# DLRM tower: new slot order with repeated table slots in the padding, a shorter list of pair copies, and a reordered step schedule with layer 1 of the third tile split

A Trainium2 kernel in raw Bass, reviewed for correctness before it was run.

## The reference

~~~python
import numpy as np
import jax
import jax.numpy as jnp
def _softmax(x, axis=-1):
    return jax.nn.softmax(x, axis=axis)
def _gelu(x):
    return jax.nn.gelu(x, approximate=True)
def _silu(x):
    return jax.nn.silu(x)
def _sigmoid(x):
    return jax.nn.sigmoid(x)
def _layernorm(x, axis=-1, eps=1e-05):
    m = jnp.mean(x, axis=axis, keepdims=True)
    v = jnp.var(x, axis=axis, keepdims=True)
    return (x - m) / jnp.sqrt(v + eps)
def _scatter_add(tgt, idx, src, axis=0):
    return tgt.at[idx].add(src)
def _segment_sum(src, seg, n):
    return jax.ops.segment_sum(src, seg, n)
kernel_name = 'mk_dlrm_tower_d1_rec_r8_502266'
def setup_inputs(seed: int=0):
    np.random.seed(seed)
    _w = jnp.asarray
    def _rec_inputs():
        import jax
        import jax.numpy as jnp
        _tk = jax.random.key(seed)
        ids = jnp.stack([jax.random.randint(jax.random.fold_in(_tk, 200 + f), (512,), 0, v, jnp.int32) for f, v in enumerate([1000, 12500, 1250, 1000, 1000, 1000, 125000, 1000, 1250, 12500, 1250, 1000, 12500, 12500, 12500, 1000, 12500, 1000, 1000, 1000, 12500, 1000, 1250, 1250, 1250, 1250])], axis=1)
        tbl_0 = 0.05 * jax.random.normal(jax.random.fold_in(_tk, 500 + 0), (1000, 128), jnp.float32)
        tbl_1 = 0.05 * jax.random.normal(jax.random.fold_in(_tk, 500 + 1), (12500, 128), jnp.float32)
        tbl_2 = 0.05 * jax.random.normal(jax.random.fold_in(_tk, 500 + 2), (1250, 128), jnp.float32)
        tbl_3 = 0.05 * jax.random.normal(jax.random.fold_in(_tk, 500 + 3), (1000, 128), jnp.float32)
        tbl_4 = 0.05 * jax.random.normal(jax.random.fold_in(_tk, 500 + 4), (1000, 128), jnp.float32)
        tbl_5 = 0.05 * jax.random.normal(jax.random.fold_in(_tk, 500 + 5), (1000, 128), jnp.float32)
        tbl_6 = 0.05 * jax.random.normal(jax.random.fold_in(_tk, 500 + 6), (125000, 128), jnp.float32)
        tbl_7 = 0.05 * jax.random.normal(jax.random.fold_in(_tk, 500 + 7), (1000, 128), jnp.float32)
        tbl_8 = 0.05 * jax.random.normal(jax.random.fold_in(_tk, 500 + 8), (1250, 128), jnp.float32)
        tbl_9 = 0.05 * jax.random.normal(jax.random.fold_in(_tk, 500 + 9), (12500, 128), jnp.float32)
        tbl_10 = 0.05 * jax.random.normal(jax.random.fold_in(_tk, 500 + 10), (1250, 128), jnp.float32)
        tbl_11 = 0.05 * jax.random.normal(jax.random.fold_in(_tk, 500 + 11), (1000, 128), jnp.float32)
        tbl_12 = 0.05 * jax.random.normal(jax.random.fold_in(_tk, 500 + 12), (12500, 128), jnp.float32)
        tbl_13 = 0.05 * jax.random.normal(jax.random.fold_in(_tk, 500 + 13), (12500, 128), jnp.float32)
        tbl_14 = 0.05 * jax.random.normal(jax.random.fold_in(_tk, 500 + 14), (12500, 128), jnp.float32)
        tbl_15 = 0.05 * jax.random.normal(jax.random.fold_in(_tk, 500 + 15), (1000, 128), jnp.float32)
        tbl_16 = 0.05 * jax.random.normal(jax.random.fold_in(_tk, 500 + 16), (12500, 128), jnp.float32)
        tbl_17 = 0.05 * jax.random.normal(jax.random.fold_in(_tk, 500 + 17), (1000, 128), jnp.float32)
        tbl_18 = 0.05 * jax.random.normal(jax.random.fold_in(_tk, 500 + 18), (1000, 128), jnp.float32)
        tbl_19 = 0.05 * jax.random.normal(jax.random.fold_in(_tk, 500 + 19), (1000, 128), jnp.float32)
        tbl_20 = 0.05 * jax.random.normal(jax.random.fold_in(_tk, 500 + 20), (12500, 128), jnp.float32)
        tbl_21 = 0.05 * jax.random.normal(jax.random.fold_in(_tk, 500 + 21), (1000, 128), jnp.float32)
        tbl_22 = 0.05 * jax.random.normal(jax.random.fold_in(_tk, 500 + 22), (1250, 128), jnp.float32)
        tbl_23 = 0.05 * jax.random.normal(jax.random.fold_in(_tk, 500 + 23), (1250, 128), jnp.float32)
        tbl_24 = 0.05 * jax.random.normal(jax.random.fold_in(_tk, 500 + 24), (1250, 128), jnp.float32)
        tbl_25 = 0.05 * jax.random.normal(jax.random.fold_in(_tk, 500 + 25), (1250, 128), jnp.float32)
        _rk = jax.random.fold_in(_tk, 7)
        r_dense_features = -0.000520686 + 1.00062 * jax.random.normal(jax.random.fold_in(_rk, 101), (512, 128), jnp.float32)
        W_top1 = 0.0405887 * jax.random.normal(jax.random.fold_in(_tk, 801), (607, 512), jnp.float32)
        W_top2 = 0.0441942 * jax.random.normal(jax.random.fold_in(_tk, 802), (512, 256), jnp.float32)
        W_top3 = 0.0625 * jax.random.normal(jax.random.fold_in(_tk, 803), (256, 1), jnp.float32)
        b_top1 = jnp.zeros((512,), jnp.float32)
        b_top2 = jnp.zeros((256,), jnp.float32)
        return (r_dense_features, ids, tbl_0, tbl_1, tbl_2, tbl_3, tbl_4, tbl_5, tbl_6, tbl_7, tbl_8, tbl_9, tbl_10, tbl_11, tbl_12, tbl_13, tbl_14, tbl_15, tbl_16, tbl_17, tbl_18, tbl_19, tbl_20, tbl_21, tbl_22, tbl_23, tbl_24, tbl_25, W_top1, b_top1, W_top2, b_top2, W_top3)
    r_dense_features, ids, tbl_0, tbl_1, tbl_2, tbl_3, tbl_4, tbl_5, tbl_6, tbl_7, tbl_8, tbl_9, tbl_10, tbl_11, tbl_12, tbl_13, tbl_14, tbl_15, tbl_16, tbl_17, tbl_18, tbl_19, tbl_20, tbl_21, tbl_22, tbl_23, tbl_24, tbl_25, W_top1, b_top1, W_top2, b_top2, W_top3 = _rec_inputs()
    def _L0_rec_setup():
        import jax, jax.numpy as jnp
        import numpy as np
        B, F, D = (2048, 26, 128)
        key = jax.random.key(seed)
        k1, k2 = jax.random.split(key)
        dense_features = jax.random.normal(k1, (B, D), dtype=jnp.float32)
        sparse_values = jax.random.normal(k2, (B, F, D), dtype=jnp.float32)
        return {'dense_features': dense_features, 'sparse_values': sparse_values}
    _L0_rec_all = _L0_rec_setup()
    _L0_rec_in = {k: v for k, v in _L0_rec_all.items() if k in ()}
    del _L0_rec_all
    return {'r_dense_features': r_dense_features, 'ids': ids, 'tbl_0': tbl_0, 'tbl_1': tbl_1, 'tbl_2': tbl_2, 'tbl_3': tbl_3, 'tbl_4': tbl_4, 'tbl_5': tbl_5, 'tbl_6': tbl_6, 'tbl_7': tbl_7, 'tbl_8': tbl_8, 'tbl_9': tbl_9, 'tbl_10': tbl_10, 'tbl_11': tbl_11, 'tbl_12': tbl_12, 'tbl_13': tbl_13, 'tbl_14': tbl_14, 'tbl_15': tbl_15, 'tbl_16': tbl_16, 'tbl_17': tbl_17, 'tbl_18': tbl_18, 'tbl_19': tbl_19, 'tbl_20': tbl_20, 'tbl_21': tbl_21, 'tbl_22': tbl_22, 'tbl_23': tbl_23, 'tbl_24': tbl_24, 'tbl_25': tbl_25, 'W_top1': W_top1, 'b_top1': b_top1, 'W_top2': W_top2, 'b_top2': b_top2, 'W_top3': W_top3}
def reference(r_dense_features, ids, tbl_0, tbl_1, tbl_2, tbl_3, tbl_4, tbl_5, tbl_6, tbl_7, tbl_8, tbl_9, tbl_10, tbl_11, tbl_12, tbl_13, tbl_14, tbl_15, tbl_16, tbl_17, tbl_18, tbl_19, tbl_20, tbl_21, tbl_22, tbl_23, tbl_24, tbl_25, W_top1, b_top1, W_top2, b_top2, W_top3):
    import jax
    import jax.numpy as jnp
    def _L0_rec_ref(dense_features, sparse_values):
        import jax, jax.numpy as jnp
        import numpy as np
        B, F, D = (2048, 26, 128)
        sd = jnp.einsum('bfd,bd->bf', sparse_values, dense_features)
        ss = jnp.einsum('bfd,bgd->bfg', sparse_values, sparse_values)
        iu, ju = jnp.triu_indices(F, k=1)
        pairs = ss[:, iu, ju]
        return jnp.concatenate([dense_features, sd, pairs], axis=1)
    e = jnp.stack([tbl_0[ids[:, 0]], tbl_1[ids[:, 1]], tbl_2[ids[:, 2]], tbl_3[ids[:, 3]], tbl_4[ids[:, 4]], tbl_5[ids[:, 5]], tbl_6[ids[:, 6]], tbl_7[ids[:, 7]], tbl_8[ids[:, 8]], tbl_9[ids[:, 9]], tbl_10[ids[:, 10]], tbl_11[ids[:, 11]], tbl_12[ids[:, 12]], tbl_13[ids[:, 13]], tbl_14[ids[:, 14]], tbl_15[ids[:, 15]], tbl_16[ids[:, 16]], tbl_17[ids[:, 17]], tbl_18[ids[:, 18]], tbl_19[ids[:, 19]], tbl_20[ids[:, 20]], tbl_21[ids[:, 21]], tbl_22[ids[:, 22]], tbl_23[ids[:, 23]], tbl_24[ids[:, 24]], tbl_25[ids[:, 25]]], axis=1)
    z = _L0_rec_ref(r_dense_features, e)
    z = z.reshape(z.shape[0], -1)
    h = jnp.concatenate([z, r_dense_features], axis=1)
    h = jnp.maximum(h @ W_top1 + b_top1, 0.0)
    h = jnp.maximum(h @ W_top2 + b_top2, 0.0)
    y = h @ W_top3
    return y
_drawn_inputs = setup_inputs
def setup_inputs(seed=0):
    import zlib
    import numpy as np
    out = dict(_drawn_inputs(seed))
    spreads = {'b_top1': (0.0, 0.1), 'b_top2': (0.0, 0.1)}
    factors = {}
    for name, (base, spread) in spreads.items():
        noise = np.random.default_rng([zlib.crc32(name.encode()), seed]).standard_normal(out[name].shape)
        drawn = base * np.exp(spread * noise) if base else spread * noise
        out[name] = jnp.asarray(drawn.astype(out[name].dtype))
    for name, factor in factors.items():
        out[name] = (out[name] * factor).astype(out[name].dtype)
    return out
~~~

## The kernel before

This version passed the check below.

~~~python
import itertools
from contextlib import ExitStack
import concourse.bass as bass
from concourse import mybir
BATCH = 512
FEATURES = 26
DIM = 128
TILE = 128
TILES = BATCH // TILE
HIDDEN1 = 512
HIDDEN2 = 256
SLOT_PITCH = 32
ONEHOT_TABLES = [0, 3, 4, 2, 5, 7, 11, 15, 17, 18, 19, 21]
ONEHOT_ROWS = [1250 if f in (2, 8, 10, 22, 23, 24, 25) else 1000 for f in ONEHOT_TABLES]
ROW_PARTS = 125
CHUNKS = [rows // ROW_PARTS for rows in ONEHOT_ROWS]
ROW_PIECES = [(0, 112), (112, ROW_PARTS)]
ID_ROWS = 32
IDS_AHEAD = 3
STAGES = 3
TABLE_BUFFERS = STAGES
STAGE_CHUNKS = [max(CHUNKS[s::STAGES]) for s in range(STAGES)]
ID_BUFFERS = 3
SLOTS = FEATURES + 1
GATHERED_TABLES = [f for f in range(FEATURES) if f not in ONEHOT_TABLES]
N_ONEHOT = len(ONEHOT_TABLES)
N_GATHERED = len(GATHERED_TABLES)
DENSE_SLOT = N_ONEHOT
FIRST_GATHERED_SLOT = N_ONEHOT + 1
SLOT_FEATURE = ONEHOT_TABLES + [FEATURES] + GATHERED_TABLES
PAIR_CHUNKS = 4
BIAS_ROW = SLOTS
FULL_COPIES = [(0, 0, 4, 1), (1, 0, 23, 1), (2, 0, 8, 1), (3, 0, 0, 1)]
PAIR_COPIES = [(q, c, a, step, PAIR_CHUNKS, SLOTS if q == 0 else SLOT_PITCH) for q, c, a, step in FULL_COPIES]
PAIR_COPIES += [(1, 0, 8, 1, 4, 12), (2, 0, 19, 3, 1, 23), (0, 0, 16, 1, 3, 18), (2, 1, 20, 1, 3, 22)]
PAIR_COPIES += [(3, 0, 12, 1, 4, 16), (2, 0, 3, 1, 4, 8), (0, 0, 0, 2, 2, 3)]
def dlrm_tower(nc, gather_ids, onehot_ids, spread, tables, dense_t, w_pairs, w_dense, small, w2, identity,
               out):
    F32, I32 = mybir.dt.float32, mybir.dt.int32
    F16, F32R = mybir.dt.float16, mybir.dt.float32r
    ALU, ACT = mybir.AluOpType, mybir.ActivationFunctionType
    BATCH_T = 4
    BATCHES = -(-N_GATHERED // BATCH_T)
    BATCH_SIZE = [min(BATCH_T, N_GATHERED - BATCH_T * b) for b in range(BATCHES)]
    QUARTER = TILE // 4
    GATHERS_AHEAD, GATHERS_PER_TABLE = 4, 3
    LATER_GATHERS = GATHERS_AHEAD + GATHERS_PER_TABLE * (N_ONEHOT + 1)
    HELD_BY_DOTS = {37: 1, 44: 2, 51: 3}
    WARMING = 29
    WARMING_BETWEEN = 6
    CHUNKS1 = HIDDEN1 // 128
    CHUNKS2 = HIDDEN2 // 128
    ctx = ExitStack()
    with ctx:
        def sb(name, shape, dt=F32):
            return ctx.enter_context(nc.sbuf_tensor(name, shape, dt))
        def pb(name, shape):
            return ctx.enter_context(nc.psum_tensor(name, shape, F32))
        def sem(name):
            return ctx.enter_context(nc.semaphore(name))
        gather_idx = sb("gather_idx", [128, TILES, N_GATHERED], I32)
        rows = sb("rows", [128, 2, N_GATHERED, DIM])
        embT = sb("embT", [128, BATCH, SLOT_PITCH])
        pairs = sb("pairs", [128, 2, PAIR_CHUNKS, TILE])
        ident = sb("ident", [128, 128])
        ids_i = sb("ids_i", [ID_ROWS, BATCH], I32)
        ids_f = sb("ids_f", [128, BATCH], F16)
        spread_f = sb("spread_f", [128, N_ONEHOT * ROW_PARTS], F16)
        ids_h = sb("ids_h", [ROW_PARTS, ID_BUFFERS, BATCH], F16)
        warmed = sb("warmed", [128, 128], F16)
        zeros = sb("zeros", [128, 128], F16)
        table = [sb(f"table{i}", [ROW_PARTS, n, DIM]) for i, n in enumerate(STAGE_CHUNKS)]
        high = [sb(f"high{i}", [ROW_PARTS, n, DIM], F32R) for i, n in enumerate(STAGE_CHUNKS)]
        low = [sb(f"low{i}", [ROW_PARTS, n, DIM], F32R) for i, n in enumerate(STAGE_CHUNKS)]
        onehot = [sb(f"onehot{i}", [ROW_PARTS, n, BATCH], F32R) for i, n in enumerate(STAGE_CHUNKS)]
        denseT = sb("denseT", [128, BATCH])
        wp = sb("wp", [128, PAIR_CHUNKS, HIDDEN1])
        wd = sb("wd", [128, 2, HIDDEN1])
        w2s = sb("w2s", [128, CHUNKS1, HIDDEN2])
        smalls = sb("smalls", [128, 2 * CHUNKS2])
        b2s, w3s = smalls[:, 0:CHUNKS2], smalls[:, CHUNKS2:2 * CHUNKS2]
        y = wd[0:1, 1, :]
        h1 = sb("h1", [128, 2, CHUNKS1, TILE])
        h2 = sb("h2", [128, 2, CHUNKS2, TILE])
        turned = pb("turned", [128, BATCH_T, TILE])
        dots = pb("dots", [128, QUARTER, 2 * SLOT_PITCH])
        hidden = [pb(f"hidden{i}", [128, CHUNKS1, TILE]) for i in range(2)]
        last_layers = pb("last_layers", [128, 512])
        HALF_BATCH = BATCH // 2
        banks = [dots[:, 8 * i:8 * (i + 1), :].rearrange("p a b -> p (a b)") for i in range(4)]
        relative = banks[2:4]
        selected = [banks[0], banks[1], hidden[0].rearrange("p a b -> p (a b)")]
        late = {N_ONEHOT - 2: last_layers[:, 0:HALF_BATCH],
                N_ONEHOT - 1: hidden[1][:, 0:2, :].rearrange("p a b -> p (a b)")}
        def hidden_block(t, m):
            if t == TILES - 1 and m >= CHUNKS1 // 2:
                return turned[:, m, :]
            return hidden[t % 2][:, m, :]
        gather_ids_loaded = sem("gather_ids_loaded")
        ident_loaded = sem("ident_loaded")
        spread_loaded = sem("spread_loaded")
        onehot_ids_loaded = sem("onehot_ids_loaded")
        first_loaded = [sem(f"first_loaded{i}") for i in range(2)]
        table_loaded = [sem(f"table_loaded{i}") for i in range(TABLE_BUFFERS)]
        mlp_loaded = sem("mlp_loaded")
        dense_loaded = sem("dense_loaded")
        gathered = [[sem(f"gathered{i}_{b}") for b in range(BATCHES)] for i in range(2)]
        zeros_ready = sem("zeros_ready")
        ids_padded = sem("ids_padded")
        spread_padded = sem("spread_padded")
        ids_converted = sem("ids_converted")
        ids_spread = sem("ids_spread")
        ids_relative = sem("ids_relative")
        high_ready = sem("high_ready")
        low_ready = sem("low_ready")
        onehot_ready = sem("onehot_ready")
        table_selected = sem("table_selected")
        table_placed = sem("table_placed")
        dense_placed = sem("dense_placed")
        weights_added = sem("weights_added")
        transposed = sem("transposed")
        batch_placed = [sem("batch_placed_act"), sem("batch_placed_dve")]
        pairs_filled = sem("pairs_filled")
        pads_zeroed = sem("pads_zeroed")
        dots_done = sem("dots_done")
        pairs_copied = [sem("pairs_copied_act"), sem("pairs_copied_dve")]
        layer1_done = sem("layer1_done")
        h1_ready = sem("h1_ready")
        layer2_done = sem("layer2_done")
        h2_ready = [sem("h2_ready_act"), sem("h2_ready_dve")]
        layer3_done = sem("layer3_done")
        y_ready = sem("y_ready")
        stored = sem("stored")
        def half(i):
            return CHUNKS[i] // 2
        def parts(i):
            return [(0, half(i)), (half(i), CHUNKS[i])] if i == 0 else [(0, CHUNKS[i])]
        def onehots_to(i, chunk):
            return sum(CHUNKS[0:i]) + chunk + 1
        def highs_to(i, chunk):
            return sum(len(parts(n)) for n in range(i)) + sum(first <= chunk for first, _ in parts(i))
        def lows_to(i, chunk):
            return 2 * i + 1 + chunk // half(i)
        def loads_of(i):
            return i // TABLE_BUFFERS + (i % TABLE_BUFFERS > 0)
        NAMES = {"T": "table", "D": "dots", "C": "copies", "B": "batch", "P": "dense", "L": "layer1", "R": "relu1",
                 "M": "layer2", "H": "relu2", "Y": "layer3", "V": "result", "A": "late half"}
        STEPS = [(NAMES[w[0]], *map(int, w[1:].split("."))) for w in """
            T0 T1 B0.0 T2 T3 B0.1 T4 B0.2 T5 B0.3 T6 B1.0 T7 B1.1 T8 B1.2 T9 B1.3 T10.0 T11.0 B2.0
            D0 C0.0 T10.1 T10.2 T10.3 T10.4 A10 T11.1 T11.2 T11.3 T11.4 C0.1 P0 B2.1 B2.2 A11
            D1 C1.0 B2.3 L0.0 L0.1 R0 C1.1 P1 B3.0 M0 H0
            D2 Y0 C2.0 V0 B3.1 L1.0 L1.1 R1 C2.1 P2 B3.2 M1 H1 B3.3
            D3 Y1 C3.0 V1 L2.0 L2.1 R2 C3.1 P3 M2 H2
            L3.0 Y2 V2 L3.1 R3 M3 H3 Y3 V3""".split()]
        PLACERS = [0, 0, 0, 0, 0, 0, 0, 0, 0, 0, 1, 1, 1, 1, 0, 1]
        BATCHES_BEFORE_LATE = 9
        BATCH_BANKS = "TLTLTLTLTTLTTTTD"
        BEFORE_LATE = BATCH_BANKS.rindex("L", 0, BATCHES_BEFORE_LATE)
        LAST_IN_L = BATCH_BANKS.rindex("L")
        def batch_no(t, b):
            return t * BATCHES + b
        def batch_placer(n):
            return PLACERS[n]
        def placed_by(engine, n):
            return sum(batch_placer(b) == engine for b in range(n))
        MLP_LOADS = [(smalls[:, :], small), (wd[:, :, :], w_dense), (w2s[:, :, :], w2)]
        MLP_LOADS += [(wp[:, c:last, :], w_pairs[:, c:last, :]) for c, last in ((0, 2), (2, PAIR_CHUNKS))]
        MLP_LOADED = 16 * len(MLP_LOADS)
        block = ctx.enter_context(nc.Block())
        @block.sync
        def _(sp):
            def load_rows(i, first, last, done):
                rows_of_part = tables[ONEHOT_TABLES[i]][:, :].rearrange("(p c) d -> p c d", c=CHUNKS[i])
                for a, b in ROW_PIECES:
                    sp.dma_start(table[i % TABLE_BUFFERS][a:b, first:last, :], rows_of_part[a:b, first:last, :]
                                 ).then_inc(done, 16)
            def load_table(i):
                if i >= TABLE_BUFFERS:
                    sp.wait_ge(low_ready, lows_to(i - TABLE_BUFFERS, CHUNKS[i - TABLE_BUFFERS] - 1))
                load_rows(i, 0, CHUNKS[i], table_loaded[i % TABLE_BUFFERS])
            def load_weights(n):
                dst, src = MLP_LOADS[n]
                sp.dma_start(dst, src).then_inc(mlp_loaded, 16)
            sp.dma_start(gather_idx[:, :, :], gather_ids).then_inc(gather_ids_loaded, 16)
            sp.dma_start(spread_f[0:ID_ROWS, :], spread).then_inc(spread_loaded, 16)
            for n, (first, last) in enumerate(parts(0)):
                load_rows(0, first, last, first_loaded[n])
            load_table(1)
            load_table(2)
            sp.dma_start(ident[:, :], identity).then_inc(ident_loaded, 16)
            load_table(3)
            load_table(4)
            sp.dma_start(denseT[:, :], dense_t).then_inc(dense_loaded, 16)
            load_table(5)
            for i in range(6, N_ONEHOT):
                load_table(i)
                if i - 6 < len(MLP_LOADS):
                    load_weights(i - 6)
            sp.wait_ge(y_ready, TILES)
            sp.dma_start(out, y).then_inc(stored, 16)
            sp.wait_ge(stored, 16)
        @block.gpsimd
        def _(pool):
            for start, end in ((ID_ROWS, 64), (64, 128)):
                nc.gpsimd.memset(spread_f[start:end, :], 0.0).then_inc(spread_padded, 1)
            pool.wait_ge(gather_ids_loaded, 16)
            for t in range(TILES):
                for n in range(N_GATHERED):
                    b = n // BATCH_T
                    k = t * N_GATHERED + n
                    if GATHERS_AHEAD + GATHERS_PER_TABLE <= k < LATER_GATHERS:
                        pool.wait_ge(table_selected, (k - GATHERS_AHEAD) // GATHERS_PER_TABLE)
                    if k in HELD_BY_DOTS:
                        pool.wait_ge(dots_done, HELD_BY_DOTS[k])
                    if t >= 2 and n % BATCH_T == 0:
                        pool.wait_ge(transposed, batch_no(t - 2, b) + 1)
                    pool.indirect_dma_start(
                        out=rows[:, t % 2, n, :], out_offset=None, in_=tables[GATHERED_TABLES[n]][:, :],
                        in_offset=bass.IndirectOffsetOnAxis(ap=gather_idx[:, t, n:n + 1], axis=0),
                    ).then_inc(gathered[t % 2][b], 16)
        def transposes_of(n):
            bank = {"L": last_layers[:, :], "D": banks[0]}.get(BATCH_BANKS[n])
            return turned if bank is None else bank.rearrange("p (a b) -> p a b", a=BATCH_T)
        def place_batch(eng, copy, engine, t, b):
            eng.wait_ge(transposed, batch_no(t, b) + 1)
            n, s = BATCH_SIZE[b], FIRST_GATHERED_SLOT + BATCH_T * b
            copy(embT[:, t * TILE:(t + 1) * TILE, s:s + n].rearrange("p b s -> p s b"),
                 transposes_of(batch_no(t, b))[:, 0:n, :]).then_inc(batch_placed[engine], 1)
        COPIES = [[(j, copy) for j in quarters for copy in PAIR_COPIES[0:4]] +
                  [(j, copy) for copy in PAIR_COPIES[4:] for j in quarters] for quarters in ((0, 1), (2, 3))]
        ALL = 2 * len(PAIR_COPIES)
        def copy_dots(eng, copy, engine, t, i):
            if i == 0:
                eng.wait_ge(dots_done, t + 1)
                if t == 0:
                    eng.wait_ge(pairs_filled, 1)
                if t >= 2:
                    eng.wait_ge(layer1_done, 2 * (t - 1))
            for n in range(ALL * i // 2, ALL * (i + 1) // 2):
                j, (q, c, column, step, columns, height) = COPIES[engine][n]
                first = SLOTS * (j % 2) + column
                source = dots[32 * j:32 * j + height, :, first:first + step * (columns - 1) + 1:step]
                under = [k for k in range(n) if COPIES[engine][k][0] == j and COPIES[engine][k][1][0] == q]
                if under:
                    eng.wait_ge(pairs_copied[engine], ALL * t + under[-1] + 1)
                copy(pairs[32 * q:32 * q + height, t % 2, c:c + columns, QUARTER * j:QUARTER * (j + 1)],
                     source.rearrange("p g c -> p c g")).then_inc(pairs_copied[engine], 1)
        @block.scalar
        def _(act):
            def copy(dst, src):
                return nc.scalar.copy(dst, src)
            def relate_ids(i):
                act.wait_ge(ids_spread, i + 1)
                if i >= ID_BUFFERS:
                    act.wait_ge(onehot_ready, onehots_to(i - ID_BUFFERS, CHUNKS[i - ID_BUFFERS] - 1))
                nc.scalar.copy(ids_h[:, i % ID_BUFFERS, :], relative[i % 2][0:ROW_PARTS, :]).then_inc(ids_relative, 1)
            def split_high(i):
                for n, (first, last) in enumerate(parts(i)):
                    if i == 0:
                        act.wait_ge(first_loaded[n], 16 * len(ROW_PIECES))
                    else:
                        act.wait_ge(table_loaded[i % TABLE_BUFFERS], 16 * len(ROW_PIECES) * loads_of(i))
                    if i >= STAGES:
                        act.wait_ge(table_selected, i - STAGES + 1)
                    nc.scalar.copy(high[i % STAGES][:, first:last, :], table[i % TABLE_BUFFERS][:, first:last, :]
                                   ).then_inc(high_ready, 1)
            def step(kind, t, i=0):
                if kind == "table" and i == 0:
                    if t + IDS_AHEAD < N_ONEHOT:
                        relate_ids(t + IDS_AHEAD)
                    if t + STAGES < N_ONEHOT:
                        split_high(t + STAGES)
                    act.wait_ge(table_selected, t + 1)
                    samples = slice(0, HALF_BATCH if t in late else BATCH)
                    nc.scalar.copy(embT[:, samples, t], selected[t % STAGES][:, samples]).then_inc(table_placed, 1)
                elif kind == "late half":
                    act.wait_ge(table_selected, t + 1 + len(late))
                    nc.scalar.copy(embT[:, HALF_BATCH:BATCH, t], late[t]).then_inc(table_placed, 1)
                elif kind == "batch" and batch_placer(batch_no(t, i)) == 0:
                    place_batch(act, copy, 0, t, i)
                elif kind == "copies":
                    copy_dots(act, copy, 0, t, i)
                elif kind == "relu1":
                    for n in range(2):
                        act.wait_ge(layer1_done, 2 * (t + 1) if t < TILES - 1 else 2 * t + 1 + n)
                        blocks = slice(CHUNKS1 // 2 * n, CHUNKS1 // 2 * (n + 1))
                        bank = turned if t == TILES - 1 and n == 1 else hidden[t % 2]
                        nc.scalar.activation(h1[:, t % 2, blocks, :], bank[:, blocks, :], ACT.Relu
                                             ).then_inc(h1_ready, 1)
                elif kind == "relu2":
                    act.wait_ge(layer2_done, CHUNKS2 * t + 1)
                    nc.scalar.activation(h2[:, t % 2, 0, :], last_layers[:, 0:TILE], ACT.Relu,
                                         bias=b2s[:, 0:1]).then_inc(h2_ready[0], 1)
            act.dma_start(ids_i[:, :], onehot_ids).then_inc(onehot_ids_loaded, 16)
            act.wait_ge(zeros_ready, 1)
            nc.scalar.activation(warmed[:, :], zeros[:, :], ACT.Identity)
            act.wait_ge(onehot_ids_loaded, 16)
            nc.scalar.copy(ids_f[0:ID_ROWS, :], ids_i[:, :]).then_inc(ids_converted, 1)
            for i in range(IDS_AHEAD):
                relate_ids(i)
                split_high(i)
            for s in STEPS:
                step(*s)
        @block.vector
        def _(dve):
            def copy(dst, src):
                return nc.vector.tensor_copy(dst, src)
            def make_onehot(i, first, last):
                if i >= STAGES:
                    dve.wait_ge(table_selected, i - STAGES + 1)
                dve.wait_ge(ids_relative, i + 1)
                for c in range(first, last):
                    nc.vector.tensor_scalar(onehot[i % STAGES][:, c, :], ids_h[:, i % ID_BUFFERS, :], float(c),
                                            None, ALU.is_equal).then_inc(onehot_ready, 1)
            def split_low(i, n):
                first, last = half(i) * n, half(i) * (n + 1)
                dve.wait_ge(high_ready, highs_to(i, first))
                if i >= STAGES:
                    dve.wait_ge(table_selected, i - STAGES + 1)
                nc.vector.tensor_tensor(low[i % STAGES][:, first:last, :], table[i % TABLE_BUFFERS][:, first:last, :],
                                        high[i % STAGES][:, first:last, :].bitcast(F32), ALU.subtract
                                        ).then_inc(low_ready, 1)
            def step(kind, t, i=0):
                if kind == "table" and i == 0:
                    if t + 1 < N_ONEHOT:
                        make_onehot(t + 1, 0, 2)
                        split_low(t + 1, 0)
                        make_onehot(t + 1, 2, half(t + 1) + 1)
                        split_low(t + 1, 1)
                        make_onehot(t + 1, half(t + 1) + 1, CHUNKS[t + 1])
                    if t == 2:
                        dve.wait_ge(dense_loaded, 16)
                        nc.vector.tensor_copy(embT[:, :, DENSE_SLOT].rearrange("p (a g u) -> p a u g", u=2, g=QUARTER),
                                              denseT[:, :].rearrange("p (a u g) -> p a u g", u=2, g=QUARTER)
                                              ).then_inc(dense_placed, 1)
                    if t + 1 == N_ONEHOT:
                        dve.wait_ge(mlp_loaded, MLP_LOADED)
                        nc.vector.tensor_tensor(wd[:, 0, :], wd[:, 0, :], wd[:, 1, :], ALU.add
                                                ).then_inc(weights_added, 1)
                        nc.vector.memset(pairs[0:32, :, :, :], 1.0).then_inc(pairs_filled, 1)
                elif kind == "batch" and batch_placer(batch_no(t, i)) == 1:
                    place_batch(dve, copy, 1, t, i)
                elif kind == "copies":
                    copy_dots(dve, copy, 1, t, i)
                elif kind == "relu2":
                    dve.wait_ge(layer2_done, CHUNKS2 * (t + 1))
                    nc.vector.tensor_scalar(h2[:, t % 2, 1, :], hidden[t % 2][:, 0, :], b2s[:, 1:2], 0.0,
                                            ALU.add, ALU.max).then_inc(h2_ready[1], 1)
                elif kind == "result":
                    dve.wait_ge(layer3_done, t + 1)
                    nc.vector.tensor_copy(y[:, t * TILE:(t + 1) * TILE], last_layers[0:1, TILE:2 * TILE]
                                          ).then_inc(y_ready, 1)
            nc.vector.memset(zeros[:, :], 0.0).then_inc(zeros_ready, 1)
            for first, last in ((ID_ROWS, 64), (64, 128)):
                nc.vector.memset(ids_f[first:last, :], 0.0).then_inc(ids_padded, 1)
            nc.vector.memset(embT[:, :, SLOTS:SLOT_PITCH], 0.0).then_inc(pads_zeroed, 1)
            for n in range(2):
                make_onehot(0, half(0) * n, half(0) * (n + 1))
                split_low(0, n)
            for s in STEPS:
                step(*s)
        @block.tensor
        def _(pe):
            def cols(m):
                return slice(128 * m, 128 * (m + 1))
            def spread_ids(i):
                if i == 0:
                    pe.wait_ge(ids_padded, 2)
                    pe.wait_ge(spread_padded, 2)
                    pe.wait_ge(spread_loaded, 16)
                    pe.wait_ge(ids_converted, 1)
                if i >= len(relative):
                    pe.wait_ge(ids_relative, i - len(relative) + 1)
                nc.tensor.matmul(relative[i % 2][0:ROW_PARTS, :], spread_f[:, ROW_PARTS * i:ROW_PARTS * (i + 1)],
                                 ids_f[:, :], start=True, stop=True
                                 ).then_inc(ids_spread, 1)
            def warm(count):
                for _ in range(count):
                    nc.tensor.matmul(last_layers[:, 0:128], zeros[:, :], zeros[:, :], start=True, stop=True)
            def step(kind, t, i=0):
                if kind == "table" and i == 0:
                    if 0 < t < N_ONEHOT - IDS_AHEAD:
                        spread_ids(t + IDS_AHEAD)
                    if t >= STAGES:
                        pe.wait_ge(table_placed, t - STAGES + 1)
                    samples = slice(0, HALF_BATCH if t in late else BATCH)
                    for first, after in ((0, half(t)), (half(t), CHUNKS[t])):
                        order = [(part, c) for c in range(first, after) for part in (high, low)]
                        if t == 0:
                            order = [(part, c) for part in (high, low) for c in range(first, after)]
                        for part, c in order:
                            if c == first and part is high:
                                pe.wait_ge(high_ready, highs_to(t, c))
                            if c == first and part is low:
                                pe.wait_ge(low_ready, lows_to(t, c))
                            if part is high:
                                pe.wait_ge(onehot_ready, onehots_to(t, c))
                            last = nc.tensor.matmul(selected[t % STAGES][:, samples], part[t % STAGES][:, c, :],
                                                    onehot[t % STAGES][:, c, samples],
                                                    start=(part is high and c == 0),
                                                    stop=(part is low and c == CHUNKS[t] - 1))
                    last.then_inc(table_selected, 1)
                    if t == 0:
                        spread_ids(IDS_AHEAD)
                elif kind == "table":
                    if t == N_ONEHOT - 2 and i == 1:
                        placer = batch_placer(BEFORE_LATE)
                        pe.wait_ge(batch_placed[placer], placed_by(placer, BEFORE_LATE + 1))
                    for c in (2 * i - 2, 2 * i - 1):
                        for part in (high, low):
                            last = nc.tensor.matmul(late[t], part[t % STAGES][:, c, :],
                                                    onehot[t % STAGES][:, c, HALF_BATCH:BATCH],
                                                    start=(part is high and c == 0),
                                                    stop=(part is low and c == CHUNKS[t] - 1))
                    if i == 4:
                        last.then_inc(table_selected, 1)
                elif kind == "batch":
                    n = batch_no(t, i)
                    if n == 0:
                        pe.wait_ge(ident_loaded, 16)
                    pe.wait_ge(gathered[t % 2][i], 16 * BATCH_SIZE[i] * (t // 2 + 1))
                    bank = BATCH_BANKS[n]
                    if bank == "D":
                        for engine in range(2):
                            pe.wait_ge(pairs_copied[engine], ALL * t)
                    elif bank in BATCH_BANKS[0:n]:
                        previous = BATCH_BANKS.rindex(bank, 0, n)
                        placer = batch_placer(previous)
                        pe.wait_ge(batch_placed[placer], placed_by(placer, previous + 1))
                    if bank == "L" and n > BEFORE_LATE:
                        pe.wait_ge(table_placed, N_ONEHOT + 1)
                    for m in range(BATCH_SIZE[i]):
                        last = nc.tensor.transpose(transposes_of(n)[:, m, :], rows[:, t % 2, BATCH_T * i + m, :],
                                                   ident[:, :])
                    last.then_inc(transposed, 1)
                elif kind == "dots":
                    for engine in range(2):
                        pe.wait_ge(batch_placed[engine], placed_by(engine, batch_no(t + 1, 0)))
                    if t == 0:
                        pe.wait_ge(pads_zeroed, 1)
                        pe.wait_ge(dense_placed, 1)
                        pe.wait_ge(ids_relative, N_ONEHOT)
                        pe.wait_ge(table_placed, N_ONEHOT)
                    if t == HALF_BATCH // TILE:
                        pe.wait_ge(table_placed, N_ONEHOT + len(late))
                    if t >= 1:
                        for engine in range(2):
                            pe.wait_ge(pairs_copied[engine], ALL * t)
                    for g in range(QUARTER):
                        for h in range(2):
                            s = t * TILE + 2 * (QUARTER * h + g)
                            last = nc.tensor.matmul(dots[64 * h:64 * (h + 1), g, 0:2 * SLOTS],
                                                    embT[:, s:s + 2, :].rearrange("p u s -> p (u s)"),
                                                    embT[:, s:s + 2, 0:SLOTS], start=True, stop=True)
                    last.then_inc(dots_done, 1)
                elif kind == "dense":
                    if t == 0:
                        pe.wait_ge(mlp_loaded, MLP_LOADED)
                        pe.wait_ge(weights_added, 1)
                    if t == 1:
                        pe.wait_ge(table_placed, N_ONEHOT + len(late))
                    if t >= 2:
                        pe.wait_ge(h2_ready[1], t - 1)
                    if t == TILES - 1:
                        for engine in range(2):
                            pe.wait_ge(batch_placed[engine], placed_by(engine, batch_no(TILES, 0)))
                    for m in range(CHUNKS1):
                        nc.tensor.matmul(hidden_block(t, m), wd[:, 0, cols(m)], denseT[:, t * TILE:(t + 1) * TILE],
                                         start=(m == 0 or t == TILES - 1 and m == CHUNKS1 // 2), stop=False,
                                         skip_group_check=True)
                elif kind == "layer1":
                    if i == 0:
                        for engine in range(2):
                            pe.wait_ge(pairs_copied[engine], ALL * (t + 1))
                    for m in (2 * i, 2 * i + 1):
                        for c in range(PAIR_CHUNKS):
                            last = nc.tensor.matmul(hidden_block(t, m), wp[:, c, cols(m)], pairs[:, t % 2, c, :],
                                                    start=False, stop=(c == PAIR_CHUNKS - 1), skip_group_check=True)
                    last.then_inc(layer1_done, 1)
                elif kind == "layer2":
                    if t == 0:
                        placer = batch_placer(LAST_IN_L)
                        pe.wait_ge(batch_placed[placer], placed_by(placer, LAST_IN_L + 1))
                    else:
                        pe.wait_ge(y_ready, t)
                    split, results = CHUNKS1 // 2, (last_layers[:, 0:TILE], hidden[t % 2][:, 0, :])
                    order = [(m, c) for m in range(CHUNKS2) for c in range(CHUNKS1)]
                    if t == TILES - 1:
                        order.sort(key=lambda mc: mc[1] // split)
                    for m, c in order:
                        if m == 0 and c % split == 0:
                            pe.wait_ge(h1_ready, 2 * t + 1 + c // split)
                        last = nc.tensor.matmul(results[m], w2s[:, c, 128 * m:128 * (m + 1)],
                                                h1[:, t % 2, c, :], start=(c == 0), stop=(c == CHUNKS1 - 1))
                        if c == CHUNKS1 - 1:
                            last.then_inc(layer2_done, 1)
                elif kind == "layer3":
                    for c in range(CHUNKS2):
                        pe.wait_ge(h2_ready[c], t + 1)
                        last = nc.tensor.matmul(last_layers[0:1, TILE:2 * TILE], w3s[:, c:c + 1],
                                                h2[:, t % 2, c, :], start=(c == 0), stop=(c == CHUNKS2 - 1))
                    last.then_inc(layer3_done, 1)
            pe.wait_ge(zeros_ready, 1)
            warm(WARMING)
            for i in range(IDS_AHEAD):
                spread_ids(i)
                warm(WARMING_BETWEEN)
            for s in STEPS:
                step(*s)
def pair_row(a, b):
    a, b = min(a, b), max(a, b)
    if b == FEATURES:
        return DIM + a
    return DIM + FEATURES + a * (2 * FEATURES - a - 1) // 2 + b - a - 1
def kernel(**inputs):
    import numpy as np
    import concourse.bacc as bacc
    from concourse.bass_utils import run_bass_kernel_spmd
    ids = np.asarray(inputs["ids"])
    w1 = np.asarray(inputs["W_top1"])
    column = np.zeros((128, PAIR_CHUNKS), int)
    for q, c, a, step, columns, height in PAIR_COPIES:
        column[32 * q:32 * q + height, c:c + columns] = np.arange(a, a + step * columns, step)
    place, placed = np.full((128, PAIR_CHUNKS), w1.shape[0]), set()
    for p, c in itertools.product(range(128), range(PAIR_CHUNKS)):
        pair = frozenset((p % 32, int(column[p, c])))
        if p % 32 < SLOTS and len(pair) == 2 and pair not in placed:
            placed.add(pair)
            place[p, c] = pair_row(*(SLOT_FEATURE[k] for k in pair))
    assert len(placed) == SLOTS * (SLOTS - 1) // 2
    place[BIAS_ROW, 0] = w1.shape[0] + 1
    bias = np.asarray(inputs["b_top1"]).reshape(1, HIDDEN1)
    padded = np.concatenate([w1, np.zeros((1, HIDDEN1), w1.dtype), bias])
    spread = np.zeros((ID_ROWS, N_ONEHOT * ROW_PARTS), np.float16)
    for i in range(N_ONEHOT):
        spread[i, ROW_PARTS * i:ROW_PARTS * (i + 1)] = 1.0
        spread[N_ONEHOT, ROW_PARTS * i:ROW_PARTS * (i + 1)] = np.arange(0, -ONEHOT_ROWS[i], -CHUNKS[i])
    order = np.arange(BATCH).reshape(-1, 2, TILE // 4).transpose(0, 2, 1).reshape(-1)
    ids = ids[order]
    onehot_ids = np.zeros((ID_ROWS, BATCH), np.int32)
    onehot_ids[0:N_ONEHOT] = ids[:, ONEHOT_TABLES].T
    onehot_ids[N_ONEHOT] = 1
    arrays = {
        "gather_ids": ids[:, GATHERED_TABLES].reshape(TILES, TILE, N_GATHERED).transpose(1, 0, 2),
        "onehot_ids": onehot_ids,
        "spread": spread,
        "dense_t": np.asarray(inputs["r_dense_features"]).T,
        "w_pairs": padded[place],
        "w_dense": np.stack([w1[0:DIM], w1[w1.shape[0] - DIM:]], axis=1),
        "small": np.concatenate([np.asarray(inputs[n]).reshape(-1, 128).T for n in ("b_top2", "W_top3")], axis=1),
        "w2": np.asarray(inputs["W_top2"]).reshape(-1, 128, HIDDEN2).transpose(1, 0, 2),
        "identity": np.eye(128, dtype=np.float32),
    }
    arrays |= {f"tbl_{f}": np.asarray(inputs[f"tbl_{f}"]) for f in range(FEATURES)}
    arrays = {n: np.ascontiguousarray(a) for n, a in arrays.items()}
    nc = bacc.Bacc("TRN2", target_bir_lowering=False, num_devices=1)
    aps = {n: nc.dram_tensor(n, a.shape, mybir.dt.from_np(a.dtype), kind="ExternalInput").ap()
           for n, a in arrays.items()}
    out = nc.dram_tensor("out", (1, BATCH), mybir.dt.float32, kind="ExternalOutput").ap()
    dlrm_tower(nc, aps["gather_ids"], aps["onehot_ids"], aps["spread"], [aps[f"tbl_{f}"] for f in range(FEATURES)], aps["dense_t"], aps["w_pairs"], aps["w_dense"],
               aps["small"], aps["w2"], aps["identity"], out)
    r = run_bass_kernel_spmd(nc, [arrays], core_ids=[0])
    return r.results[0]["out"].reshape(BATCH, 1)
~~~

## The change

The five padding slots of each sample, formerly zeros, now hold copies of the first five one-hot table embeddings. The dot products therefore give 32 useful rows per sample, and the 351 pairs fit in eight copies per quarter instead of eleven. Slots are renumbered so that eight gathered tables come first, then the one-hot tables, the dense vector and the remaining gathered tables. The schedule is also rearranged, with the first half of tile 2's layer 1 and its relu moved ahead of the last dot products, to shorten the exposed tail.

~~~diff
--- before.py
+++ after.py
@@ -24,17 +24,20 @@
 SLOTS = FEATURES + 1
 GATHERED_TABLES = [f for f in range(FEATURES) if f not in ONEHOT_TABLES]
 N_ONEHOT = len(ONEHOT_TABLES)
 N_GATHERED = len(GATHERED_TABLES)
-DENSE_SLOT = N_ONEHOT
-FIRST_GATHERED_SLOT = N_ONEHOT + 1
-SLOT_FEATURE = ONEHOT_TABLES + [FEATURES] + GATHERED_TABLES
+LOW_GATHERED = 8
+TABLE_SLOT = [LOW_GATHERED + i for i in range(N_ONEHOT)]
+DENSE_SLOT = LOW_GATHERED + N_ONEHOT
+GATHERED_SLOT = [n if n < LOW_GATHERED else n + N_ONEHOT + 1 for n in range(N_GATHERED)]
+SLOT_FEATURE = GATHERED_TABLES[:LOW_GATHERED] + ONEHOT_TABLES + [FEATURES] + GATHERED_TABLES[LOW_GATHERED:]
+REPEATED, FIRST_REPEATED = 5, TABLE_SLOT[0]
+ROW_SLOT = [*range(SLOTS), *range(FIRST_REPEATED, FIRST_REPEATED + REPEATED)]
 PAIR_CHUNKS = 4
-BIAS_ROW = SLOTS
-FULL_COPIES = [(0, 0, 4, 1), (1, 0, 23, 1), (2, 0, 8, 1), (3, 0, 0, 1)]
-PAIR_COPIES = [(q, c, a, step, PAIR_CHUNKS, SLOTS if q == 0 else SLOT_PITCH) for q, c, a, step in FULL_COPIES]
-PAIR_COPIES += [(1, 0, 8, 1, 4, 12), (2, 0, 19, 3, 1, 23), (0, 0, 16, 1, 3, 18), (2, 1, 20, 1, 3, 22)]
-PAIR_COPIES += [(3, 0, 12, 1, 4, 16), (2, 0, 3, 1, 4, 8), (0, 0, 0, 2, 2, 3)]
+BIAS_ROW = SLOT_PITCH - 1
+FULL_COPIES = [(0, 0, 23, 1), (1, 0, 4, 1), (2, 0, 0, 1), (3, 0, 10, 1)]
+PAIR_COPIES = [(q, c, a, step, PAIR_CHUNKS, BIAS_ROW if q == 0 else SLOT_PITCH) for q, c, a, step in FULL_COPIES]
+PAIR_COPIES += [(0, 1, 8, 5, 3, 14), (3, 0, 19, 1, 4, 23), (3, 0, 5, 1, 4, 7), (1, 0, 14, 1, 4, 19)]
 def dlrm_tower(nc, gather_ids, onehot_ids, spread, tables, dense_t, w_pairs, w_dense, small, w2, identity,
                out):
     F32, I32 = mybir.dt.float32, mybir.dt.int32
     F16, F32R = mybir.dt.float16, mybir.dt.float32r
@@ -120,9 +123,9 @@
         weights_added = sem("weights_added")
         transposed = sem("transposed")
         batch_placed = [sem("batch_placed_act"), sem("batch_placed_dve")]
         pairs_filled = sem("pairs_filled")
-        pads_zeroed = sem("pads_zeroed")
+        slots_repeated = sem("slots_repeated")
         dots_done = sem("dots_done")
         pairs_copied = [sem("pairs_copied_act"), sem("pairs_copied_dve")]
         layer1_done = sem("layer1_done")
         h1_ready = sem("h1_ready")
@@ -145,14 +148,14 @@
             return i // TABLE_BUFFERS + (i % TABLE_BUFFERS > 0)
         NAMES = {"T": "table", "D": "dots", "C": "copies", "B": "batch", "P": "dense", "L": "layer1", "R": "relu1",
                  "M": "layer2", "H": "relu2", "Y": "layer3", "V": "result", "A": "late half"}
         STEPS = [(NAMES[w[0]], *map(int, w[1:].split("."))) for w in """
-            T0 T1 B0.0 T2 T3 B0.1 T4 B0.2 T5 B0.3 T6 B1.0 T7 B1.1 T8 B1.2 T9 B1.3 T10.0 T11.0 B2.0
-            D0 C0.0 T10.1 T10.2 T10.3 T10.4 A10 T11.1 T11.2 T11.3 T11.4 C0.1 P0 B2.1 B2.2 A11
-            D1 C1.0 B2.3 L0.0 L0.1 R0 C1.1 P1 B3.0 M0 H0
-            D2 Y0 C2.0 V0 B3.1 L1.0 L1.1 R1 C2.1 P2 B3.2 M1 H1 B3.3
-            D3 Y1 C3.0 V1 L2.0 L2.1 R2 C3.1 P3 M2 H2
-            L3.0 Y2 V2 L3.1 R3 M3 H3 Y3 V3""".split()]
+            T0 T1 B0.0 T2 T3 B0.1 T4 B0.2 T5 B0.3 T6 B1.0 T7 B1.1 T8 T9 B1.2 T10.0 B1.3 T11.0 B2.0 T10.1
+            D0 C0.0 T10.2 T10.3 T10.4 A10 T11.1 T11.2 T11.3 T11.4 C0.1 P0 B2.1 A11
+            D1 C1.0 B2.2 B2.3 L0.0 L0.1 R0.0 R0.1 C1.1 P1 B3.0 M0 H0
+            D2 Y0 C2.0 V0 B3.1 L1.0 L1.1 R1.0 R1.1 C2.1 P2 B3.2 M1 H1 B3.3 L2.0 R2.0
+            D3 Y1 C3.0 V1 L2.1 R2.1 C3.1 P3 M2 H2
+            L3.0 R3.0 Y2 V2 L3.1 R3.1 M3 H3 Y3 V3""".split()]
         PLACERS = [0, 0, 0, 0, 0, 0, 0, 0, 0, 0, 1, 1, 1, 1, 0, 1]
         BATCHES_BEFORE_LATE = 9
         BATCH_BANKS = "TLTLTLTLTTLTTTTD"
         BEFORE_LATE = BATCH_BANKS.rindex("L", 0, BATCHES_BEFORE_LATE)
@@ -222,9 +225,9 @@
             bank = {"L": last_layers[:, :], "D": banks[0]}.get(BATCH_BANKS[n])
             return turned if bank is None else bank.rearrange("p (a b) -> p a b", a=BATCH_T)
         def place_batch(eng, copy, engine, t, b):
             eng.wait_ge(transposed, batch_no(t, b) + 1)
-            n, s = BATCH_SIZE[b], FIRST_GATHERED_SLOT + BATCH_T * b
+            n, s = BATCH_SIZE[b], GATHERED_SLOT[BATCH_T * b]
             copy(embT[:, t * TILE:(t + 1) * TILE, s:s + n].rearrange("p b s -> p s b"),
                  transposes_of(batch_no(t, b))[:, 0:n, :]).then_inc(batch_placed[engine], 1)
         COPIES = [[(j, copy) for j in quarters for copy in PAIR_COPIES[0:4]] +
                   [(j, copy) for copy in PAIR_COPIES[4:] for j in quarters] for quarters in ((0, 1), (2, 3))]
@@ -263,31 +266,37 @@
                     if i >= STAGES:
                         act.wait_ge(table_selected, i - STAGES + 1)
                     nc.scalar.copy(high[i % STAGES][:, first:last, :], table[i % TABLE_BUFFERS][:, first:last, :]
                                    ).then_inc(high_ready, 1)
+            def repeat_slots(tile):
+                act.wait_ge(table_placed, REPEATED)
+                samples = slice(tile * TILE, (tile + 1) * TILE)
+                nc.scalar.copy(embT[:, samples, SLOTS:SLOTS + REPEATED],
+                               embT[:, samples, FIRST_REPEATED:FIRST_REPEATED + REPEATED]).then_inc(slots_repeated, 1)
             def step(kind, t, i=0):
                 if kind == "table" and i == 0:
                     if t + IDS_AHEAD < N_ONEHOT:
                         relate_ids(t + IDS_AHEAD)
                     if t + STAGES < N_ONEHOT:
                         split_high(t + STAGES)
                     act.wait_ge(table_selected, t + 1)
                     samples = slice(0, HALF_BATCH if t in late else BATCH)
-                    nc.scalar.copy(embT[:, samples, t], selected[t % STAGES][:, samples]).then_inc(table_placed, 1)
+                    nc.scalar.copy(embT[:, samples, TABLE_SLOT[t]], selected[t % STAGES][:, samples]).then_inc(table_placed, 1)
+                    if 0 <= t - REPEATED < TILES:
+                        repeat_slots(t - REPEATED)
                 elif kind == "late half":
                     act.wait_ge(table_selected, t + 1 + len(late))
-                    nc.scalar.copy(embT[:, HALF_BATCH:BATCH, t], late[t]).then_inc(table_placed, 1)
+                    nc.scalar.copy(embT[:, HALF_BATCH:BATCH, TABLE_SLOT[t]], late[t]).then_inc(table_placed, 1)
                 elif kind == "batch" and batch_placer(batch_no(t, i)) == 0:
                     place_batch(act, copy, 0, t, i)
                 elif kind == "copies":
                     copy_dots(act, copy, 0, t, i)
                 elif kind == "relu1":
-                    for n in range(2):
-                        act.wait_ge(layer1_done, 2 * (t + 1) if t < TILES - 1 else 2 * t + 1 + n)
-                        blocks = slice(CHUNKS1 // 2 * n, CHUNKS1 // 2 * (n + 1))
-                        bank = turned if t == TILES - 1 and n == 1 else hidden[t % 2]
-                        nc.scalar.activation(h1[:, t % 2, blocks, :], bank[:, blocks, :], ACT.Relu
-                                             ).then_inc(h1_ready, 1)
+                    act.wait_ge(layer1_done, 2 * (t + 1) if t < TILES - 2 else 2 * t + 1 + i)
+                    blocks = slice(CHUNKS1 // 2 * i, CHUNKS1 // 2 * (i + 1))
+                    bank = turned if t == TILES - 1 and i == 1 else hidden[t % 2]
+                    nc.scalar.activation(h1[:, t % 2, blocks, :], bank[:, blocks, :], ACT.Relu
+                                         ).then_inc(h1_ready, 1)
                 elif kind == "relu2":
                     act.wait_ge(layer2_done, CHUNKS2 * t + 1)
                     nc.scalar.activation(h2[:, t % 2, 0, :], last_layers[:, 0:TILE], ACT.Relu,
                                          bias=b2s[:, 0:1]).then_inc(h2_ready[0], 1)
@@ -352,9 +361,8 @@
                                           ).then_inc(y_ready, 1)
             nc.vector.memset(zeros[:, :], 0.0).then_inc(zeros_ready, 1)
             for first, last in ((ID_ROWS, 64), (64, 128)):
                 nc.vector.memset(ids_f[first:last, :], 0.0).then_inc(ids_padded, 1)
-            nc.vector.memset(embT[:, :, SLOTS:SLOT_PITCH], 0.0).then_inc(pads_zeroed, 1)
             for n in range(2):
                 make_onehot(0, half(0) * n, half(0) * (n + 1))
                 split_low(0, n)
             for s in STEPS:
@@ -435,10 +443,10 @@
                     last.then_inc(transposed, 1)
                 elif kind == "dots":
                     for engine in range(2):
                         pe.wait_ge(batch_placed[engine], placed_by(engine, batch_no(t + 1, 0)))
+                    pe.wait_ge(slots_repeated, t + 1)
                     if t == 0:
-                        pe.wait_ge(pads_zeroed, 1)
                         pe.wait_ge(dense_placed, 1)
                         pe.wait_ge(ids_relative, N_ONEHOT)
                         pe.wait_ge(table_placed, N_ONEHOT)
                     if t == HALF_BATCH // TILE:
@@ -471,8 +479,10 @@
                 elif kind == "layer1":
                     if i == 0:
                         for engine in range(2):
                             pe.wait_ge(pairs_copied[engine], ALL * (t + 1))
+                    elif t == TILES - 2:
+                        pe.wait_ge(h1_ready, 2 * t + 1)
                     for m in (2 * i, 2 * i + 1):
                         for c in range(PAIR_CHUNKS):
                             last = nc.tensor.matmul(hidden_block(t, m), wp[:, c, cols(m)], pairs[:, t % 2, c, :],
                                                     start=False, stop=(c == PAIR_CHUNKS - 1), skip_group_check=True)
@@ -517,15 +527,15 @@
     import concourse.bacc as bacc
     from concourse.bass_utils import run_bass_kernel_spmd
     ids = np.asarray(inputs["ids"])
     w1 = np.asarray(inputs["W_top1"])
-    column = np.zeros((128, PAIR_CHUNKS), int)
+    column = np.full((128, PAIR_CHUNKS), -1)
     for q, c, a, step, columns, height in PAIR_COPIES:
         column[32 * q:32 * q + height, c:c + columns] = np.arange(a, a + step * columns, step)
     place, placed = np.full((128, PAIR_CHUNKS), w1.shape[0]), set()
     for p, c in itertools.product(range(128), range(PAIR_CHUNKS)):
-        pair = frozenset((p % 32, int(column[p, c])))
-        if p % 32 < SLOTS and len(pair) == 2 and pair not in placed:
+        pair = frozenset((ROW_SLOT[p % 32], int(column[p, c])))
+        if column[p, c] >= 0 and len(pair) == 2 and pair not in placed:
             placed.add(pair)
             place[p, c] = pair_row(*(SLOT_FEATURE[k] for k in pair))
     assert len(placed) == SLOTS * (SLOTS - 1) // 2
     place[BIAS_ROW, 0] = w1.shape[0] + 1
~~~

## The check

The check is the build for the chip, then a run in the instruction-level simulator with its race detector on. The run must end, and the outputs must be finite and agree with the reference within bounds. The ways it can end:

A. it passes
B. a data race: two accesses to the same memory (SBUF, PSUM or DRAM) that nothing orders, a PSUM bank conflict among them
C. a semaphore race: a wait that different increments can meet, or an increment or clear that is not ordered with a wait and can change what the wait sees
D. deadlock or hang: instructions wait on each other for ever, whether the build finds the cycle, the simulator stops, or the run times out
E. NaN or inf turns up in an output or on the way
F. wrong values: finite, but they differ from the reference by more than the check allows
G. a read of memory that was never written or still holds another tile's data, or an access out of bounds
H. the build refuses the kernel: no space, an operand or instruction that the hardware rules do not allow, or a check of the builder such as low-precision accumulation
I. the chip stops the program with an error

## The review, before the run

**Pair coverage.** The host asserts that all 351 pairs are placed, so the new copies were expanded by hand.
- q0 holds columns 23, 8, 13, 18 on rows 0–13 and 23–26 on rows 14–30.
- q1 holds 14–17 on rows 0–18 and 4–7 on rows 19–31.
- q2 holds 0–3 on every row.
- q3 holds 5–8 on rows 0–6, 19–22 on rows 7–22 and 10–13 on rows 23–31.

Rows 27–31 stand for slots 8–12. The tight cases close. (8..11, 24..26) come from q0 rows 27–30. (12, 24..26) come from q3 rows 24–26 at column 12. (14..17, 18) come from q1 row 18. Duplicates keep the zero weight row.

**Bias row.** `BIAS_ROW` is 31, and the full q0 copy has height 31, so the memset 1.0 in row 31 survives. `column` is -1 there, so only the bias weight lands on it. Every other row of `pairs` is written.

**Slot layout.** Batches land at slots 0, 4, 21 and 25 with sizes 4, 4, 4, 2, and no batch straddles the tables. Tables fill 8–19, dense 20 and repeats 27–31. `SLOT_FEATURE` has the same order.

**Repeated slots.** The zero memset is gone, so slots 27–31 need a writer for all four tiles. `0 <= t - REPEATED < TILES` runs at T5 to T8, giving tiles 0–3. `act.wait_ge(table_placed, REPEATED)` orders the reads after T0–T4, which are full-batch copies; only tables 10 and 11 are split. PE waits `slots_repeated, t + 1`, and the count reaches 4. Source and destination slots do not overlap.

**Copy order.** There are sixteen copies per engine and tile, the first eight being the full ones. The two small q3 copies and the full one overlap, and `under[-1]` makes each wait for the latest earlier copy of that quarter and q. `ALL` follows the list length everywhere. ACT reads dots partitions 0–63 and DVE 64–127, so they use separate quadrants.

**T10.1 before D0.** It writes `last_layers` after waiting for batch 7, which ACT places between T10.0 and T11.0. D0 touches only the four dots banks, so the open group is not disturbed. `table_selected` still runs 12, 13, 14 for T11.0, T10.4, T11.4. B2.2 waits `table_placed` 13 before it reuses the bank.

**Gathers.** k=37 waits D0 and feeds B2.2 after D1; k=44 waits D1 and feeds B3.0; k=51 waits D2 and feeds B3.2. No cycle appears. Moving B1.2 after T9 and B1.3 after T10.0 delays only `transposed` 7 and 8.

**Split of tile 2 (least trusted place).** L2.0 and L2.1 share the bank `hidden[0]`, and R2.0 reads it between them. R2.0 waits `layer1_done` 5. L2.1 waits `h1_ready` 5, so the matmuls cannot collide with the read. D3 and Y1, which lie between, use other banks. Blocks 2 and 3 hold unfinished sums during that read, but blocks 0 and 1 are complete. The Trainium skill's "PSUM — Partial Sum Buffer" page allows a synchronised read during an accumulation group, and these groups use `skip_group_check=True`. Nothing restarts the bank before M2, which waits for both relu halves.

Tiles 0 and 1 wait for counts 2 and 4, so both relu halves read a finished bank. Tile 3's second half is in `turned`.

**Reuse of h1 and pairs.** R2.0 overwrites `h1[:, 0]`. L2.0 follows M0 on PE, so count 5 covers M0's reads. C3.0 writes `pairs[:, 1]` after `layer1_done` 4, while L2 reads buffer 0.

**Tail order.** PE runs B3.3, L2.0, D3, Y1, L2.1. ACT runs B3.2, H1, R2.0, C3.0, R2.1. DVE runs H1, B3.3, C3.0, V1. L2.0 needs only tile 2's copies, and each wait names work earlier in another queue. `y_ready` still protects `last_layers`.

**Build and numerics.** Semaphore count, memory and dtypes are unchanged. The copies start at the same partitions as before, and the new stepped slice has three columns. Only the order of fp32 sums changes.

Chances: A 0.92, B 0.025, C 0.005, D 0.015, E 0.005, F 0.015, G 0.005, H 0.008, I 0.002.

Forecast: A.

## The result

The version passed the check. It also gave the right result on a Trainium2 chip.

## An earlier try

An earlier version of this change failed with a data race:

~~~text
PsumBankConflict: PSUM bank conflict (core 0): PE WRITE(hidden0) and the earlier Activation READ(hidden0) both use PSUM bank 5, partitions 0-31, and nothing orders them: the earlier instruction is Activation instruction #112 and engine PE is only synchronized with Activation instructions through #111. Two engines may not access one 2048-byte PSUM bank within the same 32-partition quadrant at the same time, reads included and whether or not their bytes overlap (here partitions 0-127 on Activation and 0-127 on PE): the bank is one single-ported RAM per partition and the hardware does not arbitrate. On trn2 the NEFF runs to completion and NRT reports TRAINIUM_NC_ERROR_TYPE_PSUM_COLLISION (NRT_EXEC_COMPLETED_WITH_ERR, code 1004), a colliding read can return corrupted data and a colliding Activation or DVE write is mostly dropped; measured for every pairing of a PE write, an Activation read or write and a DVE read or write in one block, clean across quadrants and across banks. Order the two with a semaphore wait, or put them on different banks. (neuron-cc's scheduler fences such pairs, in a pass concourse does not run; Tile serializes the accesses to each PSUM bank.)
[cut]
~~~

From that version to this one:

~~~diff
--- before.py
+++ after.py
@@ -480,6 +480,8 @@
                     if i == 0:
                         for engine in range(2):
                             pe.wait_ge(pairs_copied[engine], ALL * (t + 1))
+                    elif t == TILES - 2:
+                        pe.wait_ge(h1_ready, 2 * t + 1)
                     for m in (2 * i, 2 * i + 1):
                         for c in range(PAIR_CHUNKS):
                             last = nc.tensor.matmul(hidden_block(t, m), wp[:, c, cols(m)], pairs[:, t % 2, c, :],
~~~

## Which parts matter

Each of these was run through the same check:

- the change without its part at lines 267 to 278 (from `def step(kind, t, i=0):`) of the kernel before: failed with a data race ("RaceCondition: Single-core race (core 0) / WRITE(embT) without proper synchronization with prior op WRITE(embT) which is Activation instruction #13, but this WRITE is only synchronized with Activation instructions through #9. / Prior Instruction I-347 : ACT TensorCopy wait:S[table_selected]>=1 out=[dt.float32@embT_set:[[16384, 128], [32, 512]]] in=[dt.float32@dots_set:[[2048, 128], [1, 512]]]  update:S[table_placed]++1")

## Why

**The split of tile 2's layer 1.** This is the only place where PE and ACT take turns on one unfinished PSUM bank. L2.0 and L2.1 both write `hidden[0]`, because `hidden_block` returns `hidden[t % 2]` for t = 2. R2.0 reads that bank between them. Two waits make the turns:
- R2.0 waits `layer1_done` for `2 * t + 1 + i` = 5, which only L2.0 supplies.
- L2.1 waits `pe.wait_ge(h1_ready, 2 * t + 1)` = 5. Tiles 0 and 1 give four increments, so the fifth is R2.0.

The earlier try decides this point. It lacked only the second wait and failed with `PE WRITE(hidden0) and the earlier Activation READ(hidden0)`. Its numbers fit: ACT runs H1 and then R2.0 next to each other, and PE's Y1 waits for H1 through `h2_ready[0]`. PE was therefore synchronised up to the instruction before R2.0, as "#112" and "through #111" say. L2.1 writes other columns than R2.0 reads, but the conflict is per bank and quadrant.

By the code, a threshold of 4 would already be met and bring the conflict back. A threshold of 6 would hang: on PE, L2.1 would wait for R2.1, and R2.1 on ACT waits `layer1_done` 6, which L2.1 itself supplies. Neither was run.

Tile 3 needs no such wait, since its blocks 2 and 3 lie in `turned`. Tiles 0 and 1 need none, since both relu halves wait for `2 * (t + 1)`. M2 restarts `hidden[0]` only in its m = 1 matmuls, after the m = 0 matmuls have waited for `h1_ready` 5 and 6.

**The slot map.** Gathered batches write slots 0, 4, 21 and 25 (sizes 4, 4, 4, 2), tables 8 to 19, dense 20, repeats 27 to 31. The written slots are disjoint, so the writes need no order among themselves; the repeats still read what T0 to T4 wrote. That depends on `TABLE_SLOT[t]` in both table copies.

The run without the `step` part shows it. There the table copies go back to slot `t`. Counting ACT's instructions from 1, with the DMA included, #13 is T0's copy, which would fill slot 0 for all samples. The second write is not named, but B0.0's copy into slots 0 to 3 fits: its `transposed` wait reaches back through PE to the third `relate_ids`, #9, because T1's `spread_ids(4)` waits for it. Both writes are then on ACT, and program order alone was not accepted.

**The repeated slots.** The zero memset is gone, so `repeat_slots` must write slots 27 to 31 for every tile. It is called at T5 to T8, for tiles 0 to 3. `act.wait_ge(table_placed, REPEATED)` covers T0 to T4, the tables it reads, on the same engine. `pe.wait_ge(slots_repeated, t + 1)` holds each tile's dots. The left-out part also held the calls, so D0 would have had no increment to meet. The race was reported first, so that hang was not seen.

**The pair list.** The host assertion demands all 351 pairs. Overlapping copies wait for the latest earlier one of the same quarter and q through `under[-1]`. The first q0 copy has height 31, so the 1.0 in row 31 stays for the bias.

**Not settled.** No run removes the `slots_repeated` wait, the `table_placed` wait in `repeat_slots`, or the `under` wait on its own. That the last two, or an explicit drain in their place, are needed is read from the code. The pass shows only that the version that has all of them passes this check.

## On a chip

The version also gave the right result on a Trainium2 chip. The PSUM page of the Trainium skill allows a synchronised read in the middle of an accumulation group, which is what R2.0 does; the same page says colliding reads can return wrong data near the edge of the overlap without an error being raised, so the error status alone could miss the earlier try's conflict in a chip run. No chip run of the earlier try is shown.

## The review in hindsight

The forecast was right, and the review named the decisive place: "L2.1 waits `h1_ready` 5, so the matmuls cannot collide with the read." It gave both counts: R2.0 waits `layer1_done` 5 and L2.1 waits `h1_ready` 5. It also said why the other tiles do not need the wait. The earlier try confirms that this single wait separates a race from a pass.

The slot layout paragraph was right as well; the run with the `step` part left out shows that overlapping slots race. The review did not say that overlapping slots would race even between two ACT copies, but with disjoint slots nothing hung on that. No real flaw shows.

## What to carry to other kernels

When one engine's pass over a PSUM bank is split so that another engine reads the first part early, check at least two orders: reader after first part, and writer's second part after reader. Disjoint columns do not help, because the conflict is per bank and quadrant. When slots in a shared buffer are renumbered, list the writers of every slot and change all of them together; a stale index can overlap another write and become a race, and in the run above the instruction count fits two copies on one engine.
